# A change to a kernel

A Trainium2 kernel in Tile for eight cores. Each change is traced through the code before it is run; then its result is given, and at the end why.

## The reference

~~~python
import numpy as np
import jax
import jax.numpy as jnp
def _softmax(x, axis=-1):
    return jax.nn.softmax(x, axis=axis)
def _gelu(x):
    return jax.nn.gelu(x, approximate=True)
def _silu(x):
    return jax.nn.silu(x)
def _sigmoid(x):
    return jax.nn.sigmoid(x)
def _layernorm(x, axis=-1, eps=1e-05):
    m = jnp.mean(x, axis=axis, keepdims=True)
    v = jnp.var(x, axis=axis, keepdims=True)
    return (x - m) / jnp.sqrt(v + eps)
def _scatter_add(tgt, idx, src, axis=0):
    return tgt.at[idx].add(src)
def _segment_sum(src, seg, n):
    return jax.ops.segment_sum(src, seg, n)
kernel_name = 'mk_seq_preln_d1_jaxref_r4_6f2c23'
def setup_float32(seed: int=0):
    np.random.seed(seed)
    _w = jnp.asarray
    def _L0_attn_setup():
        import jax, jax.numpy as jnp
        import numpy as np
        B, T, D = (2, 512, 256)
        H = 16
        DH = D // H
        EPS = 1e-06
        def _feature_map(x):
            return jax.nn.elu(x) + 1.0
        key = jax.random.key(0)
        ks = jax.random.split(key, 9)
        s = 0.02
        return {'x': jax.random.normal(ks[0], (B, T, D), dtype=jnp.float32), 'Wq': jax.random.normal(ks[1], (D, D), dtype=jnp.float32) * s, 'bq': jnp.zeros((D,), dtype=jnp.float32), 'Wk': jax.random.normal(ks[2], (D, D), dtype=jnp.float32) * s, 'bk': jnp.zeros((D,), dtype=jnp.float32), 'Wv': jax.random.normal(ks[3], (D, D), dtype=jnp.float32) * s, 'bv': jnp.zeros((D,), dtype=jnp.float32), 'Wo': jax.random.normal(ks[4], (D, D), dtype=jnp.float32) * s, 'bo': jnp.zeros((D,), dtype=jnp.float32)}
    _L0_attn_in = _L0_attn_setup()
    def _L0_ffn_setup():
        import jax, jax.numpy as jnp
        import numpy as np
        D_MODEL = 256
        HIDDEN = 256
        NUM_EXPERTS = 8
        TOP_K = 2
        key = jax.random.key(0)
        ks = jax.random.split(key, 10)
        s = 0.02
        return {'x': jax.random.normal(ks[0], (2, 512, D_MODEL), dtype=jnp.float32), 'gate_w': jax.random.normal(ks[1], (NUM_EXPERTS, D_MODEL), dtype=jnp.float32) * s, 'up_w': jax.random.normal(ks[2], (NUM_EXPERTS, D_MODEL, HIDDEN), dtype=jnp.float32) * s, 'up_b': jnp.zeros((NUM_EXPERTS, HIDDEN), dtype=jnp.float32), 'down_w': jax.random.normal(ks[3], (NUM_EXPERTS, HIDDEN, D_MODEL), dtype=jnp.float32) * s, 'down_b': jnp.zeros((NUM_EXPERTS, D_MODEL), dtype=jnp.float32), 'sh_up_w': jax.random.normal(ks[4], (D_MODEL, HIDDEN), dtype=jnp.float32) * s, 'sh_up_b': jnp.zeros((HIDDEN,), dtype=jnp.float32), 'sh_down_w': jax.random.normal(ks[5], (HIDDEN, D_MODEL), dtype=jnp.float32) * s, 'sh_down_b': jnp.zeros((D_MODEL,), dtype=jnp.float32)}
    _L0_ffn_in = _L0_ffn_setup()
    _d = {'L0_attn_x': _L0_attn_in['x'], 'L0_attn_Wq': _L0_attn_in['Wq'], 'L0_attn_bq': _L0_attn_in['bq'], 'L0_attn_Wk': _L0_attn_in['Wk'], 'L0_attn_bk': _L0_attn_in['bk'], 'L0_attn_Wv': _L0_attn_in['Wv'], 'L0_attn_bv': _L0_attn_in['bv'], 'L0_attn_Wo': _L0_attn_in['Wo'], 'L0_attn_bo': _L0_attn_in['bo'], 'L0_ffn_gate_w': _L0_ffn_in['gate_w'], 'L0_ffn_up_w': _L0_ffn_in['up_w'], 'L0_ffn_up_b': _L0_ffn_in['up_b'], 'L0_ffn_down_w': _L0_ffn_in['down_w'], 'L0_ffn_down_b': _L0_ffn_in['down_b'], 'L0_ffn_sh_up_w': _L0_ffn_in['sh_up_w'], 'L0_ffn_sh_up_b': _L0_ffn_in['sh_up_b'], 'L0_ffn_sh_down_w': _L0_ffn_in['sh_down_w'], 'L0_ffn_sh_down_b': _L0_ffn_in['sh_down_b']}
    _x0 = _d['L0_attn_x']
    _d['L0_attn_x'] = jax.random.normal(jax.random.fold_in(jax.random.key(0), 1), (2, 2048, 256), dtype=_x0.dtype)
    del _x0
    return _d
def reference_float32(L0_attn_x, L0_attn_Wq, L0_attn_bq, L0_attn_Wk, L0_attn_bk, L0_attn_Wv, L0_attn_bv, L0_attn_Wo, L0_attn_bo, L0_ffn_gate_w, L0_ffn_up_w, L0_ffn_up_b, L0_ffn_down_w, L0_ffn_down_b, L0_ffn_sh_up_w, L0_ffn_sh_up_b, L0_ffn_sh_down_w, L0_ffn_sh_down_b):
    def _L0_attn_ref(x, Wq, bq, Wk, bk, Wv, bv, Wo, bo):
        import jax, jax.numpy as jnp
        import numpy as np
        B, T, D = (2, 512, 256)
        H = 16
        DH = D // H
        EPS = 1e-06
        def _feature_map(x):
            return jax.nn.elu(x) + 1.0
        b, t, d = x.shape
        q = (x @ Wq.T + bq).reshape(b, t, H, DH).transpose(0, 2, 1, 3)
        k = (x @ Wk.T + bk).reshape(b, t, H, DH).transpose(0, 2, 1, 3)
        v = (x @ Wv.T + bv).reshape(b, t, H, DH).transpose(0, 2, 1, 3)
        q = _feature_map(q)
        k = _feature_map(k)
        kv = jnp.einsum('bhtd,bhte->bhtde', k, v)
        kv_cum = jnp.cumsum(kv, axis=2)
        numerator = jnp.einsum('bhtd,bhtde->bhte', q, kv_cum)
        k_cum = jnp.cumsum(k, axis=2)
        denominator = jnp.einsum('bhtd,bhtd->bht', q, k_cum)
        denominator = jnp.maximum(denominator, EPS)[..., None]
        out = numerator / denominator
        out = out.transpose(0, 2, 1, 3).reshape(b, t, d)
        return out @ Wo.T + bo
    def _L0_ffn_ref(x, gate_w, up_w, up_b, down_w, down_b, sh_up_w, sh_up_b, sh_down_w, sh_down_b):
        import jax, jax.numpy as jnp
        import numpy as np
        D_MODEL = 256
        HIDDEN = 256
        NUM_EXPERTS = 8
        TOP_K = 2
        b, s, d = x.shape
        xf = x.reshape(-1, d)
        shared = jax.nn.silu(x @ sh_up_w + sh_up_b) @ sh_down_w + sh_down_b
        logits = xf @ gate_w.T
        scores = jax.nn.softmax(logits, axis=-1)
        topk_w, topk_i = jax.lax.top_k(scores, TOP_K)
        topk_w = topk_w / (topk_w.sum(axis=-1, keepdims=True) + 1e-20)
        comb = (jax.nn.one_hot(topk_i, NUM_EXPERTS, dtype=xf.dtype) * topk_w[..., None]).sum(axis=1)
        h = jnp.einsum('nd,edh->neh', xf, up_w) + up_b
        h = jax.nn.silu(h)
        ye = jnp.einsum('neh,ehd->ned', h, down_w) + down_b
        y = jnp.einsum('ned,ne->nd', ye, comb).reshape(b, s, d)
        return y + shared
    x = L0_attn_x
    x = x + _L0_attn_ref(_layernorm(x, axis=-1), L0_attn_Wq, L0_attn_bq, L0_attn_Wk, L0_attn_bk, L0_attn_Wv, L0_attn_bv, L0_attn_Wo, L0_attn_bo)
    x = x + _L0_ffn_ref(_layernorm(x, axis=-1), L0_ffn_gate_w, L0_ffn_up_w, L0_ffn_up_b, L0_ffn_down_w, L0_ffn_down_b, L0_ffn_sh_up_w, L0_ffn_sh_up_b, L0_ffn_sh_down_w, L0_ffn_sh_down_b)
    return x
_drawn_inputs = setup_float32
def setup_float32(seed=0):
    import zlib
    import numpy as np
    out = dict(_drawn_inputs(seed))
    spreads = {'L0_attn_bq': (0.0, 2.0),
     'L0_attn_bk': (0.0, 2.0),
     'L0_attn_bv': (0.0, 0.1),
     'L0_attn_bo': (0.0, 0.1),
     'L0_ffn_up_b': (0.0, 0.683),
     'L0_ffn_down_b': (0.0, 0.1),
     'L0_ffn_sh_up_b': (0.0, 0.475),
     'L0_ffn_sh_down_b': (0.0, 0.1)}
    factors = {'L0_attn_Wq': 22.239, 'L0_attn_Wk': 8.0, 'L0_attn_Wv': 7.22}
    for name, (base, spread) in spreads.items():
        noise = np.random.default_rng([zlib.crc32(name.encode()), seed]).standard_normal(out[name].shape)
        drawn = base * np.exp(spread * noise) if base else spread * noise
        out[name] = jnp.asarray(drawn.astype(out[name].dtype))
    for name, factor in factors.items():
        out[name] = (out[name] * factor).astype(out[name].dtype)
    return out
def setup_inputs():
    return {k: jnp.asarray(v).astype(jnp.bfloat16) for k, v in setup_float32(0).items()}
def reference(**inputs):
    out = reference_float32(**{k: v.astype(jnp.float32) for k, v in inputs.items()})
    return jax.tree.map(lambda v: v.astype(jnp.bfloat16), out)
~~~

## The kernel

This version passes the check below. Lines that stand in the diff are not repeated here, as marked.

~~~python
import concourse.bass as bass
from concourse import mybir
from concourse.libnrt import PhysicalAddress, get_dma_mask_from_physical, logical_to_physical_core_id
AF = mybir.ActivationFunctionType
OP = mybir.AluOpType
AX = mybir.AxisListType
F32 = mybir.dt.float32
BF16 = mybir.dt.bfloat16
P = 128
NT = 4
GROUP = [list(range(8))]
def input_shard_spec():
    return {"L0_attn_x": ("core_a", ("core_b", "hbm"), None)}
def kernel(tc, ins, outs):
    nc = tc.nc
    x = ins["L0_attn_x"]
    out = outs[0]
    with (
        tc.sbuf_pool(name="const", bufs=1) as cp,
        tc.sbuf_pool(name="work", bufs=2) as wp,
        tc.psum_pool(name="psum", bufs=1) as pp,
    ):
        def psum(shape, dtype, tag, bufs, name=None):
            return pp.tile(shape, dtype, tag=tag, bufs=bufs, name=name or tag)
        x_sb = cp.tile([P, NT, 256], BF16, name="x_sb")
        xv = x[:, :, :].rearrange("b (t p) d -> p (b t) d", p=P)
        w_sb = {nm: cp.tile([P, 2, 256], BF16, name="ld_" + nm) for nm in ("Wk", "Wv", "Wq", "Wo")}
        def load_w(eng, nm):
            eng.dma_start(out=w_sb[nm][:], in_=ins["L0_attn_" + nm][:, :].rearrange("(o p) d -> p o d", p=P))
# ... lines 30 to 44 stand in the diff
        gate_sb = cp.tile([8, 256], BF16, name="gate_sb")
        nc.sync.dma_start(out=gate_sb[:], in_=ins["L0_ffn_gate_w"][:, :])
        up_sb = cp.tile([P, 9, 2, 256], BF16, name="up_sb")
# ... lines 48 to 55 stand in the diff
            nc.sync.dma_start(out=up_sb[:, 2 * g:2 * g + 2],
                              in_=ins["L0_ffn_up_w"][2 * g:2 * g + 2].rearrange("e (k p) h -> p e k h", p=P))
            nc.sync.dma_start(out=dn_sb[:, 2 * g:2 * g + 2],
                              in_=ins["L0_ffn_down_w"][2 * g:2 * g + 2].rearrange("e (k p) h -> p e k h", p=P))
        ident = cp.tile([P, P], BF16, name="ident")
        nc.gpsimd.memset(ident[:], 0.0)
        nc.gpsimd.affine_select(out=ident[:], in_=ident[:], compare_op=OP.not_equal, fill=1.0,
# ... lines 63 to 69 stand in the diff
            for i, t in enumerate(tiles):
# ... lines 71 to 78 stand in the diff
                nc.vector.tensor_scalar(out=dst[:, t, :], in0=src[:, t, :], scalar1=mv[:, i, 0:1],
# ... lines 80 to 87 stand in the diff
                                base=0, pattern=[[0, 2], [-16, 8], [0, 17]], channel_multiplier=1)
        nc.gpsimd.affine_select(out=bd[:], in_=bd[:], compare_op=OP.is_ge, fill=0.0,
                                base=15, pattern=[[0, 2], [16, 8], [0, 17]], channel_multiplier=-1)
        va = cp.tile([P, NT, 16, 17], BF16, name="va")
        nc.gpsimd.memset(va[:, :, :, 16:17], 1.0)
        cmask = cp.tile([P, 4, P], BF16, name="cmask")
        nc.gpsimd.memset(cmask[:], 1.0)
        nc.gpsimd.affine_select(out=cmask[:], in_=cmask[:], compare_op=OP.is_ge, fill=0.0,
                                base=0, pattern=[[0, 4], [1, P]], channel_multiplier=-1)
        wtab = cp.tile([P, 8, 8], F32, name="wtab")
        nc.gpsimd.memset(wtab[:], 0.0)
        for me in range(8):
            b0 = 4 * (me // 4)
            if me > b0:
                nc.gpsimd.memset(wtab[:, me, b0:me], 1.0)
        pid = nc.gpsimd.partition_id()
        wsel = cp.tile([P, 8], F32, name="wsel")
        nc.gpsimd.tensor_copy(wsel[:].unsqueeze(1), wtab[:, bass.ds(pid, 1), :])
# ... lines 106 to 120 stand in the diff
            for o in range(2):
                for i in range(2):
                    nc.tensor.transpose(ps[:, i, o * P:(o + 1) * P], w_sb[nm][:, o, i * P:(i + 1) * P], ident[:])
            evac(out=wT[nm][:], in_=ps[:])
        def x_transpose(src, dst, hb, tag, bufs, evac):
            ps = psum([P, 2, 256], BF16, tag, bufs)
            for i in range(2):
                for d in range(2):
                    nc.tensor.transpose(ps[:, d, i * P:(i + 1) * P], src[:, 2 * hb + i, d * P:(d + 1) * P], ident[:])
            evac(out=dst[:, :, hb * 256:(hb + 1) * 256], in_=ps[:])
        w_transpose("Wk", "sc", 2, nc.scalar.copy)
        w_transpose("Wv", "sc", 2, nc.scalar.copy)
        ln_apply(x_sb, [0, 1], xn, *lnA)
        x_transpose(xn, xT, 0, "tr", 1, nc.scalar.copy)
        ln_apply(x_sb, [2, 3], xn, *lnB)
        x_transpose(xn, xT, 1, "mm", 2, nc.vector.tensor_copy)
        biasT = cp.tile([P, 22], F32, name="biasT")
        ps = psum([P, 22], BF16, "tr", 1)
        nc.tensor.transpose(ps[:], brow[:], ident[0:22, 0:22])
        nc.vector.tensor_copy(biasT[:], ps[:])
        bias1 = cp.tile([P, 4], F32, name="bias1")
        nc.vector.tensor_scalar(out=bias1[:], in0=biasT[:, 0:4], scalar1=1.0, scalar2=None, op0=OP.add)
        nbias = cp.tile([P, 4], F32, name="nbias")
        nc.vector.tensor_scalar(out=nbias[:], in0=biasT[:, 0:4], scalar1=-1.0, scalar2=None, op0=OP.mult)
        phk = cp.tile([P, 2, 512], BF16, name="phk")
        phq = cp.tile([P, 2, 512], BF16, name="phq")
        def qk(nm, dst, col):
            zs = []
            for m in range(2):
                ps = psum([P, 512], F32, "mm", 2)
                zs.append(ps)
# ... lines 152 to 174 stand in the diff
            for i in range(2):
                for m in range(2):
# ... lines 177 to 183 stand in the diff
                nc.tensor.matmul(st[:, m], lhsT=ktok[:, t, m, :], rhs=va[:, t, m * 8:(m + 1) * 8, :],
                                 start=(t == 0 and m == 0), stop=(t == NT - 1), skip_group_check=True)
            if t < NT - 1:
                nc.vector.tensor_tensor(out=S[:, t + 1], in0=st[:], in1=bd[:], op=OP.mult)
        tot = cp.tile([P, 2, 8, 17], F32, name="tot")
        nc.vector.tensor_tensor(out=tot[:], in0=st[:], in1=bd[:], op=OP.mult)
        red = cp.tile([P, 2, 17], F32, name="red")
        nc.vector.tensor_reduce(out=red[:], in_=tot[:].rearrange("p m h e -> p m e h"), axis=AX.X, op=OP.add)
        every = cp.tile([P, 8, 34], F32, name="every")
        with tc.collective(replica_groups=GROUP, shared_outs=[every[:]], sems=1) as cc:
            (recv,) = cc.sems
            inc = cc.remote_dma_broadcast_einops(every[:], red[:].rearrange("p m e -> p (m e)"),
                                                 remote_sem=recv, repeat="R p f -> S p R f")
            cc.wait_inc(recv, inc, acquire=[every[:]])
        eo = cp.tile([P, 2], F32, name="eo")
        nc.vector.tensor_reduce(out=eo[:, 0:1], in_=bd[:, 0, 0:8:2, 0], axis=AX.X, op=OP.add)
        nc.vector.tensor_reduce(out=eo[:, 1:2], in_=bd[:, 0, 1:8:2, 0], axis=AX.X, op=OP.add)
        qk("Wq", phq, 0)
# ... lines 202 to 208 stand in the diff
            for j in range(4):
                sc = psum([P, 2, 2, P], F32, "sc" if j % 2 else "mm", 2)
                for m in range(2):
                    nc.tensor.matmul(sc[:, m], lhsT=phk[32 * j:32 * j + 32, m, t * P:(t + 1) * P],
                                     rhs=qm[32 * j:32 * j + 32, m, t], start=True, stop=True)
                scv = sc[:].rearrange("p m o q -> p (m o) q")
                if j % 2 == 0:
                    nc.vector.tensor_tensor(out=pT[:, t, j], in0=scv, in1=cmask[:], op=OP.mult)
                else:
                    nc.scalar.copy(out=pT[:, t, j], in_=scv)
                    nc.gpsimd.affine_select(out=pT[:, t, j], in_=pT[:, t, j], compare_op=OP.is_ge, fill=0.0,
                                            base=0, pattern=[[0, 4], [1, P]], channel_multiplier=-1)
        Sx = cp.tile([P, 2, 8, 17], BF16, name="Sx")
        def prefix():
            pre = cp.tile([P, 34, 8], F32, name="pre")
            nc.vector.tensor_tensor(out=pre[:], in0=every[:].rearrange("p r f -> p f r"),
                                    in1=wsel[:].unsqueeze(1).broadcast_to([P, 34, 8]), op=OP.mult)
# ... lines 226 to 237 stand in the diff
            if t > 0:
                for m in range(2):
                    nc.tensor.matmul(acc[:, m * 8:(m + 1) * 8, :], lhsT=phq[:, m, t * P:(t + 1) * P], rhs=S[:, t, m],
                                     start=first, stop=False, skip_group_check=True)
                    first = False
            for j in range(4):
                for m in range(2):
                    for o in range(2):
                        h = m * 8 + 2 * j + o
                        nc.tensor.matmul(acc[:, h, :], lhsT=pT[:, t, j, m * 2 + o, :], rhs=va[:, t, h, :],
                                         start=first, stop=False, skip_group_check=True)
                        first = False
            for m in range(2):
                nc.tensor.matmul(acc[:, m * 8:(m + 1) * 8, :], lhsT=phq[:, m, t * P:(t + 1) * P], rhs=Sx[:, m],
                                 start=False, stop=True, skip_group_check=True)
            den = wp.tile([P, 16], F32, name="den")
            nc.vector.tensor_scalar(out=den[:], in0=acc[:, :, 16], scalar1=1e-6, scalar2=None, op0=OP.max)
            nc.vector.reciprocal(out=den[:], in_=den[:])
            at = wp.tile([P, 16, 16], BF16, name="at")
            nc.vector.tensor_tensor(out=at[:], in0=acc[:, :, 0:16],
                                    in1=den[:].unsqueeze(2).broadcast_to([P, 16, 16]), op=OP.mult)
            return at
        def wo(t, at):
            atf = at[:].rearrange("p h e -> p (h e)")
            ps = psum([P, 2, P], BF16, "tr", 1)
            for d in range(2):
                nc.tensor.transpose(ps[:, d, :], atf[:, d * P:(d + 1) * P], ident[:])
            aT = wp.tile([P, 2, P], BF16, name="aT")
            nc.scalar.copy(out=aT[:], in_=ps[:])
            po = psum([P, 256], F32, "acc", 2)
            for ki in range(2):
                nc.tensor.matmul(po[:], lhsT=aT[:, ki, :], rhs=wT["Wo"][:, ki, :], start=(ki == 0), stop=(ki == 1))
            nc.vector.tensor_tensor(out=x1[:, t], in0=po[:], in1=xb[:, t], op=OP.add)
        def chain(hb):
            tiles = [2 * hb, 2 * hb + 1]
            ats = []
            for t in tiles:
                ats.append(attn(t))
                yield "attn"
# ... lines 277 to 283 stand in the diff
            yield "x2T"
            lg = psum([P, 2, 8], F32, "tr", 1)
            for i, t in enumerate(tiles):
                for ki in range(2):
                    nc.tensor.matmul(lg[:, i], lhsT=x2T[:, ki, t * P:(t + 1) * P], rhs=gT[:, ki, :],
                                     start=(ki == 0), stop=(ki == 1))
            mx = wp.tile([P, 2, 8], F32, name="mx")
            ix = wp.tile([P, 2, 8], mybir.dt.uint32, name="ix")
            ixf = wp.tile([P, 2, 2], F32, name="ixf")
            th = wp.tile([P, 2, 8], F32, name="th")
            ex = wp.tile([P, 2, 8], F32, name="ex")
            ssum = wp.tile([P, 2], F32, name="ssum")
            w12 = wp.tile([P, 2, 2], F32, name="w12")
            c2 = wp.tile([P, 2, 8], F32, name="c2")
            for i in range(2):
                nc.vector.max(out=mx[:, i], in_=lg[:, i])
            nc.vector.tensor_tensor(out=th[:], in0=mx[:], in1=mx[:, :, 0:1].broadcast_to([P, 2, 8]), op=OP.subtract)
            nc.scalar.activation(out=th[:], in_=th[:], func=AF.Tanh, scale=0.5)
            for i in range(2):
                nc.vector.max_index(out=ix[:, i], in_max=mx[:, i], in_values=lg[:, i])
            nc.vector.tensor_copy(ixf[:], ix[:, :, 0:2])
            nc.vector.tensor_scalar(out=ex[:], in0=th[:], scalar1=-1.0, scalar2=1.0, op0=OP.mult, op1=OP.add)
            nc.vector.reciprocal(out=ex[:], in_=ex[:])
            nc.vector.scalar_tensor_tensor(out=ex[:], in0=th[:], scalar=1.0, in1=ex[:], op0=OP.add, op1=OP.mult)
            nc.vector.tensor_reduce(out=ssum[:], in_=ex[:], axis=AX.X, op=OP.add)
            nc.vector.scalar_tensor_tensor(out=ssum[:], in0=ssum[:], scalar=1e-20, in1=ex[:, :, 1], op0=OP.mult, op1=OP.add)
            nc.vector.tensor_tensor(out=ssum[:], in0=ssum[:], in1=ex[:, :, 0], op=OP.add)
            nc.vector.reciprocal(out=ssum[:], in_=ssum[:])
            nc.vector.tensor_tensor(out=w12[:], in0=ex[:, :, 0:2], in1=ssum[:].unsqueeze(2).broadcast_to([P, 2, 2]), op=OP.mult)
            for i, t in enumerate(tiles):
                nc.vector.tensor_scalar(out=c2[:, i], in0=iota8[:], scalar1=ixf[:, i, 0:1], scalar2=w12[:, i, 0:1],
                                        op0=OP.is_equal, op1=OP.mult)
                nc.vector.tensor_scalar(out=ex[:, i], in0=iota8[:], scalar1=ixf[:, i, 1:2], scalar2=w12[:, i, 1:2],
# ... lines 317 to 391 stand in the diff
        ps = psum([P, 2, 8], BF16, "tr", 1)
        for i in range(2):
# ... lines 394 to 422 stand in the diff
                r = arm.logical % 8
                p0 = logical_to_physical_core_id((arm.logical - r) % 128, arm.node_id_4, trn_type="TRN2")
                if r == 0:
                    tot_inc = 0
                    for q in range(1, 8):
                        pq = logical_to_physical_core_id((arm.logical - r) % 128 + q, arm.node_id_4, trn_type="TRN2")
                        tot_inc += bin(get_dma_mask_from_physical(pq, arm.pa.phys)).count("1")
                    cc.wait_entry_barrier(synchronizes=[gath])
                    cc.wait_inc(recv, tot_inc, acquire=[gath])
                else:
# ... lines 433 to 448 stand in the diff
~~~

## The check

Each version is built for the chip and then run in the instruction-level simulator with its race detector on. The run must end, and the outputs must be finite and agree with the reference within bounds. A version can fail by a data race, a semaphore race, a deadlock, NaN or inf, wrong values, a read of memory that it has not written, or a refusal by the build. The simulator fills memory that was never written with NaN and refuses most reads of bytes that still belong to an earlier tile. Tile gives a tile its slot at its first write; tiles of one tag take their slots in the order in which the code first writes them, while other ready work may be reordered; a deadlock over slots is found when the kernel is built.

## Change 1, to the kernel above

~~~diff
--- before.py
+++ after.py
@@ -30,15 +30,15 @@
         nc.sync.dma_start(out=x_sb[:, 0:2, :], in_=xv[:, 0:2, :])
         nc.scalar.dma_start(out=x_sb[:, 2:4, :], in_=xv[:, 2:4, :])
         load_w(nc.sync, "Wk")
-        load_w(nc.scalar, "Wv")
+        load_w(nc.sync, "Wv")
         load_w(nc.sync, "Wq")
         brow = cp.tile([22, P], BF16, name="brow")
         nc.sync.dma_start(out=brow[2:4, :], in_=ins["L0_attn_bk"][:].rearrange("(a p) -> a p", p=P))
         nc.sync.dma_start(out=brow[0:2, :], in_=ins["L0_attn_bq"][:].rearrange("(a p) -> a p", p=P))
         nc.sync.dma_start(out=brow[4:20, :], in_=ins["L0_ffn_up_b"][:, :].rearrange("e (a p) -> (e a) p", p=P))
         nc.sync.dma_start(out=brow[20:22, :], in_=ins["L0_ffn_sh_up_b"][:].rearrange("(a p) -> a p", p=P))
-        bv_bc = cp.tile([P, 256], BF16, name="bv_bc")
-        nc.sync.dma_start(out=bv_bc[:], in_=ins["L0_attn_bv"][:].unsqueeze(0).broadcast_to([P, 256]))
+        bv_row = cp.tile([1, 256], BF16, name="bv_row")
+        nc.sync.dma_start(out=bv_row[:], in_=ins["L0_attn_bv"][:].unsqueeze(0))
         load_w(nc.sync, "Wo")
         bo_bc = cp.tile([P, 256], BF16, name="bo_bc")
         nc.sync.dma_start(out=bo_bc[:], in_=ins["L0_attn_bo"][:].unsqueeze(0).broadcast_to([P, 256]))
@@ -48,8 +48,7 @@
         dn_sb = cp.tile([P, 9, 2, 256], BF16, name="dn_sb")
         nc.sync.dma_start(out=up_sb[:, 8], in_=ins["L0_ffn_sh_up_w"][:, :].rearrange("(k p) h -> p k h", p=P))
         nc.sync.dma_start(out=dn_sb[:, 8], in_=ins["L0_ffn_sh_down_w"][:, :].rearrange("(k p) h -> p k h", p=P))
-        brhs = cp.tile([P, 256], BF16, name="brhs")
-        nc.vector.memset(brhs[:], 0.0)
+        brhs = cp.tile([9, 256], BF16, name="brhs")
         nc.sync.dma_start(out=brhs[0:8, :], in_=ins["L0_ffn_down_b"][:, :])
         nc.sync.dma_start(out=brhs[8:9, :], in_=ins["L0_ffn_sh_down_b"][:].unsqueeze(0))
         for g in range(4):
@@ -63,7 +62,13 @@
                                 base=0, pattern=[[-1, P]], channel_multiplier=1)
         mhalf = cp.tile([P, 2], F32, name="mhalf")
         nc.gpsimd.memset(mhalf[:], -0.5)
-        def ln_stats(src, tiles, key):
+        eps_t = cp.tile([P, 1], F32, name="eps_t")
+        nc.vector.memset(eps_t[:], 1e-5)
+        ones1 = cp.tile([1, P], BF16, name="ones1")
+        nc.vector.memset(ones1[:], 1.0)
+        nc.scalar.preload_act_table_set("natural_log_exp_and_others")
+        last_exp = [None]
+        def ln_stats(src, tiles, key, on_act):
             n = len(tiles)
             st6 = wp.tile([P, n, 6], F32, name="st6" + key)
             mv = wp.tile([P, n, 2], F32, name="mv" + key)
@@ -71,8 +76,12 @@
                 nc.vector.bn_stats(out=st6[:, i, :], in_=src[:, t, :])
                 nc.vector.bn_aggr(out=mv[:, i, :], in_=st6[:, i, :])
             rstd = wp.tile([P, n], F32, name="rs" + key)
-            nc.gpsimd.tensor_scalar(out=rstd[:], in0=mv[:, :, 1], scalar1=1e-5, scalar2=None, op0=OP.add)
-            nc.gpsimd.tensor_tensor(out=rstd[:], in0=rstd[:], in1=mhalf[:, 0:n], op=OP.pow)
+            if on_act:
+                nc.scalar.activation(out=rstd[:], in_=mv[:, :, 1], func=AF.Ln, bias=eps_t[:])
+                last_exp[0] = nc.scalar.activation(out=rstd[:], in_=rstd[:], func=AF.Exp, scale=-0.5)
+            else:
+                nc.gpsimd.tensor_scalar(out=rstd[:], in0=mv[:, :, 1], scalar1=1e-5, scalar2=None, op0=OP.add)
+                nc.gpsimd.tensor_tensor(out=rstd[:], in0=rstd[:], in1=mhalf[:, 0:n], op=OP.pow)
             return mv, rstd
         def ln_apply(src, tiles, dst, mv, rstd):
             for i, t in enumerate(tiles):
@@ -80,8 +89,8 @@
                                         scalar2=rstd[:, i:i + 1], op0=OP.subtract, op1=OP.mult)
         xn = cp.tile([P, NT, 256], BF16, name="xn")
         xT = cp.tile([P, 2, 512], BF16, name="xT")
-        lnA = ln_stats(x_sb, [0, 1], "a")
-        lnB = ln_stats(x_sb, [2, 3], "a")
+        lnA = ln_stats(x_sb, [0, 1], "a", True)
+        lnB = ln_stats(x_sb, [2, 3], "a", True)
         bd = cp.tile([P, 2, 8, 17], BF16, name="bd")
         nc.gpsimd.memset(bd[:], 1.0)
         nc.gpsimd.affine_select(out=bd[:], in_=bd[:], compare_op=OP.is_ge, fill=0.0,
@@ -106,15 +115,10 @@
         iota8 = cp.tile([P, 8], F32, name="iota8")
         nc.gpsimd.iota(out=iota8[:], pattern=[[1, 8]], base=0, channel_multiplier=0,
                        allow_small_or_imprecise_dtypes=True)
-        comb = cp.tile([P, NT, P], BF16, name="comb")
+        comb = cp.tile([P, NT, 16], F32, name="comb")
         nc.gpsimd.memset(comb[:], 0.0)
         nc.gpsimd.memset(comb[:, :, 8:9], 1.0)
-        xb = cp.tile([P, NT, 256], F32, name="xb")
-        for t in range(NT):
-            nc.gpsimd.tensor_tensor(out=xb[:, t], in0=x_sb[:, t], in1=bo_bc[:], op=OP.add)
-        gathA = cp.tile([P, 8, 2, 256], BF16, name="gathA")
-        gathB = cp.tile([P, 8, 2, 256], BF16, name="gathB")
-        nc.gpsimd.memset(gathA[:].bitcast(F32), 0.0)
+        combb = cp.tile([P, NT, 16], BF16, name="combb")
         wT = {nm: cp.tile([P, 2, 256], BF16, name="T_" + nm) for nm in ("Wk", "Wv", "Wq", "Wo")}
         def w_transpose(nm, tag, bufs, evac):
             ps = psum([P, 2, 256], BF16, tag, bufs)
@@ -152,23 +156,20 @@
                 for ki in range(2):
                     nc.tensor.matmul(ps[:], lhsT=wT[nm][:, ki, m * P:(m + 1) * P], rhs=xT[:, ki, :],
                                      start=(ki == 0), stop=(ki == 1))
-            es = [wp.tile([P, 512], F32, name="eexp%d" % m) for m in range(2)]
-            nc.scalar.activation(out=es[0][:], in_=zs[0][:], func=AF.Relu, bias=nbias[:, col:col + 1], scale=-1.0)
-            nc.vector.tensor_scalar(out=es[1][:], in0=zs[1][:], scalar1=biasT[:, col + 1:col + 2], scalar2=0.0,
-                                    op0=OP.add, op1=OP.min)
-            nc.scalar.activation(out=es[0][:], in_=es[0][:], func=AF.Exp, scale=-1.0)
-            nc.scalar.activation(out=es[1][:], in_=es[1][:], func=AF.Exp)
-            for m in range(2):
+            for m in range(2):
+                e = wp.tile([P, 512], F32, name="eexp", bufs=4)
+                nc.scalar.activation(out=e[:], in_=zs[m][:], func=AF.Relu, bias=nbias[:, col + m:col + m + 1], scale=-1.0)
+                nc.scalar.activation(out=e[:], in_=e[:], func=AF.Exp, scale=-1.0)
                 nc.vector.scalar_tensor_tensor(out=dst[:, m, :], in0=zs[m][:], scalar=bias1[:, col + m:col + m + 1],
-                                               in1=es[m][:], op0=OP.add, op1=OP.max)
+                                               in1=e[:], op0=OP.add, op1=OP.max)
         qk("Wk", phk, 2)
         for t in range(NT):
             ps = psum([P, 256], F32, "sc", 2)
             for ki in range(2):
                 nc.tensor.matmul(ps[:], lhsT=xT[:, ki, t * P:(t + 1) * P], rhs=wT["Wv"][:, ki, :],
-                                 start=(ki == 0), stop=(ki == 1))
-            nc.vector.tensor_tensor(out=va[:, t, :, 0:16], in0=ps[:].rearrange("p (h e) -> p h e", e=16),
-                                    in1=bv_bc[:].rearrange("p (h e) -> p h e", e=16), op=OP.add)
+                                 start=(ki == 0), stop=False)
+            nc.tensor.matmul(ps[:], lhsT=ones1[:], rhs=bv_row[:], start=False, stop=True)
+            nc.scalar.copy(out=va[:, t, :, 0:16], in_=ps[:].rearrange("p (h e) -> p h e", e=16))
         ktok = cp.tile([P, NT, 2, P], BF16, name="ktok")
         for u in range(2):
             ps = psum([P, 2, 2, P], BF16, "acc", 2)
@@ -177,7 +178,7 @@
                     nc.tensor.transpose(ps[:, i, m, :], phk[:, m, (2 * u + i) * P:(2 * u + i + 1) * P], ident[:])
             (nc.scalar.copy if u == 0 else nc.vector.tensor_copy)(out=ktok[:, 2 * u:2 * u + 2], in_=ps[:])
         w_transpose("Wq", "tr", 1, nc.scalar.copy)
-        st = psum([P, 2, 8, 17], F32, "dacc", 1)
+        st = psum([P, 2, 8, 17], F32, "st", 1)
         S = cp.tile([P, NT, 2, 8, 17], BF16, name="S")
         for t in range(NT):
             for m in range(2):
@@ -202,7 +203,7 @@
         qm = cp.tile([P, 2, NT, 2, P], BF16, name="qm")
         for m in range(2):
             for o in range(2):
-                nc.vector.tensor_scalar(out=qm[:, m, :, o, :], in0=phq[:, m, :].rearrange("p (t q) -> p t q", q=P),
+                nc.gpsimd.tensor_scalar(out=qm[:, m, :, o, :], in0=phq[:, m, :].rearrange("p (t q) -> p t q", q=P),
                                         scalar1=eo[:, o:o + 1], scalar2=None, op0=OP.mult)
         pT = cp.tile([P, NT, 4, 4, P], BF16, name="pT")
         def scores(t):
@@ -226,12 +227,12 @@
             spf = cp.tile([P, 2, 17], F32, name="spf")
             nc.vector.tensor_reduce(out=spf[:].rearrange("p m e -> p (m e)"), in_=pre[:], axis=AX.X, op=OP.add)
             nc.vector.tensor_tensor(out=Sx[:], in0=bd[:], in1=spf[:].unsqueeze(2).broadcast_to([P, 2, 8, 17]), op=OP.mult)
+        xb = cp.tile([P, NT, 256], F32, name="xb")
         x1 = cp.tile([P, NT, 256], F32, name="x1")
         x2n = cp.tile([P, NT, 256], BF16, name="x2n")
         x2T = cp.tile([P, 2, 512], BF16, name="x2T")
         gT = cp.tile([P, 2, 8], BF16, name="gT")
-        combT = cp.tile([P, 512], BF16, name="combT")
-        bc = cp.tile([P, 8, 512], BF16, name="bc")
+        combT = cp.tile([16, 512], BF16, name="combT")
         def attn(t):
             acc = psum([P, 16, 17], F32, "acc", 2)
             first = True
@@ -277,7 +278,10 @@
             for t, at in zip(tiles, ats):
                 wo(t, at)
             yield "wo"
-            ln = ln_stats(x1, tiles, "b")
+            ln = ln_stats(x1, tiles, "b", hb == 0)
+            if hb == 0:
+                with tc.issue_after(last_exp[0].ins):
+                    nc.scalar.preload_act_table_set("silu_and_others")
             ln_apply(x1, tiles, x2n, *ln)
             yield "ln"
             x_transpose(x2n, x2T, hb, "tr", 1, nc.scalar.copy)
@@ -317,75 +321,47 @@
                                         op0=OP.is_equal, op1=OP.mult)
             nc.vector.tensor_tensor(out=comb[:, 2 * hb:2 * hb + 2, 0:8], in0=c2[:], in1=ex[:], op=OP.add)
             yield "router"
-            for g in range(4):
-                pb = psum([P, 2, 2, P], F32, "acc", 2)
-                for q in range(2):
-                    for i, t in enumerate(tiles):
-                        e = 2 * g + q
-                        nc.tensor.matmul(pb[:, q, i], lhsT=comb[:, t, e:e + 1].broadcast_to([P, P]), rhs=ident[:],
-                                         start=True, stop=True)
-                nc.scalar.copy(out=bc[:, 2 * g:2 * g + 2, hb * 256:(hb + 1) * 256],
-                               in_=pb[:].rearrange("p q i t -> p q (i t)"))
-            ps = psum([P, 256], BF16, "tr", 1)
-            for i, t in enumerate(tiles):
-                nc.tensor.transpose(ps[:, i * P:(i + 1) * P], comb[:, t, :], ident[:])
+            nc.gpsimd.tensor_copy(combb[:, 2 * hb:2 * hb + 2, :], comb[:, 2 * hb:2 * hb + 2, :])
+            ps = psum([16, 256], BF16, "tr", 1)
+            for i, t in enumerate(tiles):
+                nc.tensor.transpose(ps[:, i * P:(i + 1) * P], combb[:, t, :], ident[:])
             nc.vector.tensor_copy(combT[:, hb * 256:(hb + 1) * 256], ps[:])
             yield "bc"
         y = cp.tile([P, NT, 256], BF16, name="y")
-        def moe(hb):
-            tiles = [2 * hb, 2 * hb + 1]
-            order = (8, 0, 1, 2, 3, 4, 5, 6, 7)
-            hcs = {}
-            def up(e):
-                ps = psum([P, 2, 256], F32, "mm" if order.index(e) % 2 else "sc", 2)
+        yacc = cp.tile([P, NT, 256], F32, name="yacc")
+        ORDER = (8, 0, 1, 2, 3, 4, 5, 6, 7)
+        def up(hb, e):
+            n = ORDER.index(e)
+            ps = psum([P, 2, 256], F32, ("mm", "mm", "st")[n % 3], (2, 2, 1)[n % 3])
+            for m in range(2):
+                for ki in range(2):
+                    nc.tensor.matmul(ps[:, m], lhsT=up_sb[:, e, ki, m * P:(m + 1) * P],
+                                     rhs=x2T[:, ki, hb * 256:(hb + 1) * 256], start=(ki == 0), stop=(ki == 1))
+            hh = wp.tile([P, 2, 256], BF16, name="hh", bufs=9)
+            col = 20 if e == 8 else 4 + 2 * e
+            for m in range(2):
+                nc.scalar.activation(out=hh[:, m], in_=ps[:, m], func=AF.Silu, bias=biasT[:, col + m:col + m + 1])
+            return hh
+        def down(hb, e, hh, tiles):
+            ps = psum([P, 2, 256], F32, "sc", 2)
+            for t in tiles:
+                i = t - 2 * hb
                 for m in range(2):
-                    for ki in range(2):
-                        nc.tensor.matmul(ps[:, m], lhsT=up_sb[:, e, ki, m * P:(m + 1) * P],
-                                         rhs=x2T[:, ki, hb * 256:(hb + 1) * 256], start=(ki == 0), stop=(ki == 1))
-                hh = wp.tile([P, 2, 256], BF16, name="hh", bufs=8)
-                col = 20 if e == 8 else 4 + 2 * e
-                for m in range(2):
-                    nc.scalar.activation(out=hh[:, m], in_=ps[:, m], func=AF.Silu, bias=biasT[:, col + m:col + m + 1])
-                hcs[e] = hh
-            def scale(e):
-                if e < 8:
-                    hc = wp.tile([P, 2, 256], BF16, name="hc", bufs=4)
-                    nc.vector.tensor_tensor(
-                        out=hc[:], in0=hcs[e][:],
-                        in1=bc[:, e, hb * 256:(hb + 1) * 256].unsqueeze(1).broadcast_to([P, 2, 256]), op=OP.mult)
-                    hcs[e] = hc
-            up(8)
-            yield "up8"
-            up(0)
-            yield "up0"
-            up(1)
-            yield "up1"
-            up(2)
-            yield "up2"
-            dacc = psum([P, 2, 256], F32, "dacc", 1)
-            def down(e):
-                for i, t in enumerate(tiles):
-                    for m in range(2):
-                        nc.tensor.matmul(dacc[:, i], lhsT=hcs[e][:, m, i * P:(i + 1) * P], rhs=dn_sb[:, e, m, :],
-                                         start=(e == 8 and i == 0 and m == 0), stop=False, skip_group_check=True)
-            down(8)
-            yield "down8"
-            for n in range(8):
-                scale(n)
-                if n + 3 < 8:
-                    up(n + 3)
-                down(n)
-                yield "down%d" % n
-            for i, t in enumerate(tiles):
-                nc.tensor.matmul(dacc[:, i], lhsT=combT[:, t * P:(t + 1) * P], rhs=brhs[:], start=False, stop=True,
-                                 skip_group_check=True)
-            nc.vector.tensor_tensor(out=y[:, tiles[0]:tiles[1] + 1], in0=dacc[:], in1=x1[:, tiles[0]:tiles[1] + 1], op=OP.add)
-            yield "y"
-        def until(g, what):
-            for s in g:
-                if s == what:
-                    return
-        cA, cB, mA, mB = chain(0), chain(1), moe(0), moe(1)
+                    nc.tensor.matmul(ps[:, i], lhsT=hh[:, m, i * P:(i + 1) * P], rhs=dn_sb[:, e, m, :],
+                                     start=(m == 0), stop=(m == 1))
+            a, b = tiles[0], tiles[-1] + 1
+            if e == 8:
+                nc.vector.tensor_tensor(out=yacc[:, a:b], in0=ps[:, a - 2 * hb:b - 2 * hb], in1=x1[:, a:b], op=OP.add)
+            else:
+                for t in tiles:
+                    nc.vector.scalar_tensor_tensor(out=(y if e == 7 else yacc)[:, t], in0=ps[:, t - 2 * hb],
+                                                   scalar=comb[:, t, e:e + 1], in1=yacc[:, t], op0=OP.mult, op1=OP.add)
+        def down_bias(hb, tiles):
+            ps = psum([P, 2, 256], F32, "sc", 2)
+            for i, t in enumerate(tiles):
+                nc.tensor.matmul(ps[:, i], lhsT=combT[0:9, t * P:(t + 1) * P], rhs=brhs[:], start=True, stop=True)
+            a, b = tiles[0], tiles[-1] + 1
+            nc.vector.tensor_tensor(out=yacc[:, a:b], in0=ps[:], in1=yacc[:, a:b], op=OP.add)
         scores(0)
         scores(1)
         w_transpose("Wo", "tr", 1, nc.scalar.copy)
@@ -394,29 +370,24 @@
             nc.tensor.transpose(ps[:, i, :], gate_sb[:, i * P:(i + 1) * P], ident[0:8, 0:8])
         nc.vector.tensor_copy(gT[:], ps[:])
         prefix()
-        next(cA)
-        next(cA)
+        for t in range(NT):
+            nc.gpsimd.tensor_tensor(out=xb[:, t], in0=x_sb[:, t], in1=bo_bc[:], op=OP.add)
+        for _ in chain(0):
+            pass
         scores(2)
-        until(cA, "wo")
         scores(3)
-        nc.gpsimd.memset(gathB[:].bitcast(F32), 0.0)
-        until(cA, "x2T")
-        next(cB)
-        until(cA, "router")
-        until(mA, "up0")
-        next(cB)
-        until(cA, "bc")
-        until(mA, "up1")
-        until(cB, "wo")
-        until(mA, "down0")
-        until(cB, "ln")
-        until(mA, "down2")
-        until(cB, "x2T")
-        until(mA, "down4")
-        until(cB, "router")
-        until(mA, "down6")
-        until(cB, "bc")
-        until(mA, "down7")
+        for _ in chain(1):
+            pass
+        gathA = cp.tile([P, 8, 2, 256], BF16, name="gathA")
+        gathB = cp.tile([P, 2, 8, 256], BF16, name="gathB")
+        for h in range(4):
+            nc.gpsimd.memset(gathA[:, 2 * h:2 * h + 2].bitcast(F32), 0.0)
+        for h in range(4):
+            nc.gpsimd.memset(gathB[:, h // 2, 4 * (h % 2):4 * (h % 2) + 4].bitcast(F32), 0.0)
+        for e in ORDER:
+            down(0, e, up(0, e), [0, 1])
+            if e == 1:
+                down_bias(0, [0, 1])
         ov = out[:, :, :].rearrange("b (r t p) d -> p (b r) t d", p=P, t=NT)
         def piece(cc, recv, gath, dsts, srcs):
             for arm in tc.SwitchCoreId([mybir.EngineType.Pool], n=512):
@@ -433,16 +404,22 @@
                     dst = PhysicalAddress.from_phys(p0)
                     mask = get_dma_mask_from_physical(arm.pa.phys, p0)
                     cc.remote_dma(dsts(r), srcs, remote_sem=recv, pid=dst.pnc, routing_id=dst.rid, dma_engine_mask=mask)
-        until(mB, "up0")
-        until(mA, "y")
-        with tc.collective(replica_groups=GROUP, shared_outs=[gathA[:], gathB[:]], sems=2) as cc:
-            until(mB, "down3")
+        gB = [gathB[:, 0], gathB[:, 1]]
+        with tc.collective(replica_groups=GROUP, shared_outs=[gathA[:], gB[0], gB[1]], sems=3) as cc:
+            hs = {}
+            for e in ORDER[:6]:
+                down(1, e, up(1, e), [2, 3])
+                if e == 1:
+                    down_bias(1, [2, 3])
             piece(cc, cc.sems[0], gathA[:], lambda r: gathA[:, r], y[:, 0:2])
             nc.sync.dma_start(out=ov[:, 0, 0:2], in_=y[:, 0:2])
             for t in range(2):
                 nc.sync.dma_start(out=ov[:, 1:8, t], in_=gathA[:, 1:8, t])
-            until(mB, "y")
-            piece(cc, cc.sems[1], gathB[:], lambda r: gathB[:, r], y[:, 2:4])
-        nc.sync.dma_start(out=ov[:, 0, 2:4], in_=y[:, 2:4])
-        for t in range(2):
-            (nc.sync if t else nc.scalar).dma_start(out=ov[:, 1:8, 2 + t], in_=gathB[:, 1:8, t])
+            for e in ORDER[6:]:
+                hs[e] = up(1, e)
+            for t in (2, 3):
+                for e in ORDER[6:]:
+                    down(1, e, hs[e], [t])
+                nc.sync.dma_start(out=ov[:, 0, t], in_=y[:, t])
+                piece(cc, cc.sems[t - 1], gB[t - 2], lambda r: gathB[:, t - 2, r], y[:, t])
+                nc.sync.dma_start(out=ov[:, 1:8, t], in_=gathB[:, t - 2, 1:8])
~~~

### Trace

1. Hunks in order.
- Loads: `Wv` moves to `nc.sync`; `bv_bc` becomes `bv_row` [1,256]; `brhs` shrinks to [9,256] without its memset.
- New constants: `eps_t`, `ones1`, a table preload and `last_exp`. `ln_stats` gets an ACT path with Ln then Exp.
- `comb` becomes F32 [P,4,16], `combb` is its BF16 copy, and `combT` becomes [16,512]; `bc` goes. `xb`, `gathA` and `gathB` move later.
- `qk` uses Relu then Exp for both halves, with `eexp` at four bufs. The v bias is added by a matmul with K=1.
- Tag "dacc" becomes "st". The `qm` products move to GpSimd.
- The MoE becomes `up`, `down` and `down_bias`, accumulating in `yacc`; `up` rotates over mm, mm, st, and `down` uses sc.
- The generator interleaving is removed. `gathB` becomes [P,2,8,256], there are three semaphores, and the last send is one piece per tile.

2. PSUM count. The tags are sc 2, mm 2, acc 2, tr 1 and st 1, which is 8 tiles. The largest is [P,2,256] F32, 2048 bytes, one bank. Eight banks hold exactly that, and no "dacc" remains in the diff.

3. v projection. `ps` [P,256] takes ki=0 with start, ki=1 without, then `lhsT=ones1[:], rhs=bv_row[:]` with K=1, giving bv[e] on every row. `ones1` is written by `nc.vector.memset(ones1[:], 1.0)`, `bv_row` by its DMA. `nc.scalar.copy(out=va[:, t, :, 0:16]` leaves column 16 to the existing memset of ones. The values equal the old ones.

4. `qk`. Relu with scale -1 and `nbias` gives max(-(z+b),0). Exp with scale -1 gives exp(min(z+b,0)). The max with z+b+1 is elu+1. The columns `col + m` match `bias1`. Two mm tiles are alive and mm has two slots; after the STT reads both are free for the scores.

5. LayerNorm. Ln with `bias=eps_t[:]` computes ln(var+eps), and Exp with scale -0.5 gives the reciprocal root. Could the table be wrong? The set named in the first preload holds both exp and ln; the Trainium skill says a missing function gives garbage without a fault, and that a back-end pass puts a load before every activation needing one. The second preload sits behind `last_exp[0].ins`, which `ln_stats(x1, tiles, "b", hb == 0)` has just set when hb is 0. No Exp or Ln is written after it, since hb=1 uses the GpSimd pow. Tanh and Silu follow, as they already did.

6. `qm` on GpSimd. `phq`, `eo` and `qm` are all SBUF, so GpSimd's lack of a PSUM port does not matter. `eo` is complete before `qk("Wq", phq, 0)`. `xb` is also on GpSimd, reads `x_sb` and `bo_bc`, and is written before `chain(0)` first traces `wo`, which reads `xb[:, t]`.

7. Router output. `comb` is memset to 0 with column 8 at 1.0; columns 0 to 7 come from c2+ex. `combb` copies all 16 columns of two tiles. The transpose takes [128,16] BF16 into `ps` [16,128] BF16, so dtypes agree. `combT[0:9, ...]` and `brhs[:]` both have 9 partitions. Rows 0 to 7 of `brhs` come from down_b and row 8 from sh_down_b, so every row read is written and dropping the memset exposes nothing.

8. MoE for hb=0. First trip: e=8, n=0, tag mm; `up` writes both halves, ACT writes `hh`, `down` fills ps[:,0] and ps[:,1], and `yacc[:, 0:2]` = ps + x1. No earlier reader of `yacc` exists. e=0: n=1, mm; `yacc` = ps*comb + yacc. e=1: n=2, tag st, followed by `down_bias`. Last trip: e=7, n=8, st; the output goes to `y`. Is the st slot free at n=2? The first `st` tile's last reader is the `tot` product, long before.

Two groups share a bank in `up` and `down`. Does the second start destroy the first? Group i=0 ends with m=1 before i=1 starts. The start clears bits and not data, and no later matmul adds to the first half.

The STT has one PSUM input (`ps`) and one SBUF tensor, plus an F32 [P,1] scalar. That satisfies the limit of one PSUM tensor input for VectorE.

9. MoE for hb=1. `ORDER[:6]` is 8,0,1,2,3,4 with the bias at e=1. `ORDER[6:]` is 5,6,7; their `up` tiles take n=6 mm, 7 mm, 8 st, and three `hh` tiles are held against nine bufs. For t=2, i=0, `ps[:, 0]` alone is written and read; for t=3, i=1, `ps[:, 1]` alone. So no unwritten half is read. `y[:, 2]` is written by e=7 before its DMA and send, and `y[:, 3]` likewise.

10. Order without the generators. `scores(0)` and `scores(1)` precede `chain(0)`, which uses `pT` 0 and 1; `scores(2)` and `scores(3)` precede `chain(1)`. `prefix()` writes `Sx` first. Two `acc` tiles are alive in attention, both read into `at` before `po` takes that tag. `at` has two bufs for two tiles. No cycle shows.

11. Gather. `gathA` memset: h=0..3 covers sources 0..7. `gathB` memset: h=0 covers [0,0:4], h=1 [0,4:8], h=2 [1,0:4], h=3 [1,4:8], so everything is written. These memsets are traced before `tc.collective`, and core r=0 passes `wait_entry_barrier(synchronizes=[gath])`.

Pieces use `cc.sems[0]`, then `sems[t - 1]`, which is 1 for t=2 and 2 for t=3; each is used once, so no increments mix. The lambda reads `t` late, but is called inside `piece` within the same trip. The shapes are `gathB[:, t-2, r]` [P,256] from `y[:, t]` [P,256]. `tot_inc` counts mask bits and not bytes, and all 128 partitions remain, so halving the piece leaves the sum as it was.

Reads: `ov[:, 1:8, t]` is [P,7,256] and so is `gathB[:, t-2, 1:8]`. On core 0 they come after `cc.wait_inc(recv, tot_inc, acquire=[gath])` with the matching slice. On others the memset zeros are read, and no arm targets them.

12. Could Pool block in a ring? Core 0's Pool waits in piece 0 for seven senders. The senders need core 0's entry signal, which follows memsets placed earlier, and their own `y[:, 0:2]`. Core 0's later Pool work is only pieces 1 and 2, while `combb` for hb=1 lies before the collective. No back edge to core 0 appears.

13. Space. `bc` (8 KiB) and the `hc` tiles (4 KiB) leave, and `yacc` brings 4 KiB; `eexp` keeps 8 KiB. There is no net growth.

14. Weighing. No definite fault was found. The riskiest access is the DMA from the `gathB` slices inside the collective with slices as `shared_outs`, closed by the wait's `acquire` on the same slice. How the builder treats the preloads and sliced shared outputs is not settled by the printed lines. The forecast is a pass.

Verdict before the run: it passes the check (chance of passing: 77 in 100).

### Result

The version passed the check.

## Why change 1 passed

A near version produced NaN or inf:

~~~text
concourse.bass_interp.WorkerFailure: Worker process crashed during simulation: 1 (exit code 1)
Worker 1 raised bass_rust.NonfiniteError: dt.float32@mm_318_set:[[512, 128], [1, 512]]_acted has 128 nonfinite elements, 0.1953125%
~~~

From that version to this one:

~~~diff
--- before.py
+++ after.py
@@ -145,4 +145,6 @@
         bias1 = cp.tile([P, 4], F32, name="bias1")
         nc.vector.tensor_scalar(out=bias1[:], in0=biasT[:, 0:4], scalar1=1.0, scalar2=None, op0=OP.add)
+        nbias = cp.tile([P, 4], F32, name="nbias")
+        nc.vector.tensor_scalar(out=nbias[:], in0=biasT[:, 0:4], scalar1=-1.0, scalar2=None, op0=OP.mult)
         phk = cp.tile([P, 2, 512], BF16, name="phk")
         phq = cp.tile([P, 2, 512], BF16, name="phq")
@@ -157,6 +159,6 @@
             for m in range(2):
                 e = wp.tile([P, 512], F32, name="eexp", bufs=4)
-                nc.scalar.activation(out=e[:], in_=zs[m][:], func=AF.Exp, bias=biasT[:, col + m:col + m + 1])
-                nc.gpsimd.tensor_scalar(out=e[:], in0=e[:], scalar1=1.0, scalar2=None, op0=OP.min)
+                nc.scalar.activation(out=e[:], in_=zs[m][:], func=AF.Relu, bias=nbias[:, col + m:col + m + 1], scale=-1.0)
+                nc.scalar.activation(out=e[:], in_=e[:], func=AF.Exp, scale=-1.0)
                 nc.vector.scalar_tensor_tensor(out=dst[:, m, :], in0=zs[m][:], scalar=bias1[:, col + m:col + m + 1],
                                                in1=e[:], op0=OP.add, op1=OP.max)
~~~

The near version broke in the feature map in `qk`. The passing lines clamp before the exponential: `func=AF.Relu, bias=nbias[...], scale=-1.0` gives max(-(z+b), 0), then `func=AF.Exp, scale=-1.0` has an argument never above 0. So `e` lies between 0 and 1 whatever z is, and the `op1=OP.max` step gives elu+1.

The near version ran `AF.Exp` directly on `zs[m]` with `biasT` and clamped only afterwards, with `op0=OP.min` against 1.0 on GpSimd. The unclamped exponential can overflow fp32 for a large positive z+b. The message fits: a 128 by 512 float32 operand of an `mm` tile, `_acted`, with 128 nonfinite of 65536 (0.1953125%). Only the hunk with the `Exp` line and the `nbias` it needs differ.

The deciding rule comes from the message and the code: a nonfinite activation result stops the run, even if the later `min` would turn inf into 1. Which elements overflowed is not printed. From the drawn scales of the q projection (0.02 × 22.239 over 256 inputs, and a bias of spread 2) z+b has a spread near 7.4, so the count of 128 is not explained by those numbers.

On a chip. No chip run of this version is shown, and a pass in the simulator leaves that open.

The trace in hindsight. The forecast was right. Step 4 decided the arithmetic that matters, writing exp(min(z+b,0)), but it never asked what an unclamped exponential would do; the access it called riskiest was the DMA from `gathB`.

Step 12 is false: "Core 0's Pool waits in piece 0 for seven senders". `cc.wait_inc(recv, tot_inc, acquire=[gath])` has no `block_collective=True`, so it only declares a count and holds no engine; later accesses to `gath` wait. The conclusion that no ring forms still holds.

The result settles the doubts of step 14 about the preloads and the sliced `shared_outs`. Step 13 omits the ninth `hh` buffer (1 KiB), yet its claim of no net growth stands.

To carry over. When an activation's clamp moves before or after an `Exp`, check that the argument is bounded above at the `Exp` itself, since the simulator rejects a nonfinite intermediate even if a later `min` would hide it.
